# A change to a kernel

A Trainium2 kernel in raw Bass. Each change is traced through the code before it is run; then its result is given, and at the end why.

## The inputs

From the reference program:

~~~python
kernel_name = 'mk_adj_resnorm_d4_adj_r2_b09a2d'
~~~

The reference program's inputs, by name, type and shape:

~~~text
x: float32 [1354, 128]
adj: float32 [1354, 1354]
L0_gnn_Wq: float32 [1024, 128]
L0_gnn_Wk: float32 [1024, 128]
L0_gnn_Wv: float32 [1024, 128]
L0_gnn_Wo: float32 [128, 1024]
L1_gnn_W: float32 [128, 128]
L1_gnn_b: float32 [128]
L2_gnn_kernel: float32 [128, 128]
L2_gnn_bias: float32 [128]
L3_gnn_v_node_feats: float32 [4096, 128]
L3_gnn_uv_W1: float32 [128, 128]
L3_gnn_uv_b1: float32 [128]
L3_gnn_uv_W2: float32 [128, 128]
L3_gnn_uv_b2: float32 [128]
L3_gnn_uv_W3: float32 [128, 128]
L3_gnn_uv_b3: float32 [128]
L3_gnn_vu_W1: float32 [128, 128]
L3_gnn_vu_b1: float32 [128]
L3_gnn_vu_W2: float32 [128, 128]
L3_gnn_vu_b2: float32 [128]
L3_gnn_vu_W3: float32 [128, 128]
L3_gnn_vu_b3: float32 [128]
~~~

## The kernel

This version passes the check below. Parts that the changes do not touch are left out, as marked.

~~~python
from contextlib import ExitStack
import concourse.bass as bass
from concourse import mybir
F32 = mybir.dt.float32
BF16 = mybir.dt.bfloat16
ALU = mybir.AluOpType
ACT = mybir.ActivationFunctionType
AX = mybir.AxisListType
N = 1354
D = 128
H = 8
P = 128
T = -(-N // P)
NPAD = T * P
KROWS = -(-N // T)
NKEYS = [KROWS if t < N - T * (KROWS - 1) else KROWS - 1 for t in range(T)]
RP = [min(P, N - P * i) for i in range(T)]
G = N * D
SCALE = float(D) ** -0.5
EPS = 1e-5
HG = 4
NG = D // HG
CW = [452, 452, 450]
C0 = [0, 452, 904]
MW = 452
M0 = [0, 451, 902]
# ... lines 27 to 33 stand in the diff
MAXROWS = ZROWS + PARTS
ALLROWS = MAXROWS + PARTS
V1 = H + 1
RING = 6
# ... lines 38 to 57 stand in the diff
PROPS = [("x", (0,), "silu"), ("out", (0,), "silu"), ("x", (1,), "relu"),
         ("x", UV, "leaky"), ("out", VU, "leaky"), ("out", UV, "leaky"), ("out", VU, "leaky"), ("out", UV, "leaky")]
# ... lines 60 to 62 left out
def build(nc, x, adj, wqkv, wo, weights, biases, out):
    ctx = ExitStack()
    with ctx:
        def sem(name):
            return ctx.enter_context(nc.semaphore(name))
        def sb(name, shape, dt):
# ... lines 69 to 87 stand in the diff
        avg = sb("avg", [P, P], F32)
        EBSZ = MULS * 452
        QSZ, KSZ = 2 * HG * NPAD // 2, 2 * HG * N // 2
        RSZ = RING * HG * 452
        arena = sb("arena", [P, EBSZ + QSZ + KSZ + RSZ], F32)
        EB0, Q0, K0, R0 = 0, EBSZ, EBSZ + QSZ, EBSZ + QSZ + KSZ
        def carve(at, shape, rows=P, dt=F32):
            size = 1
            for n in shape:
                size *= n
            words = size if dt == F32 else size // 2
            v = arena[0:rows, at:at + words]
            if dt != F32:
                v = v.bitcast(dt)
            if len(shape) == 1:
                return v
            names = "abcd"[: len(shape)]
            return v.rearrange(f"p ({' '.join(names)}) -> p {' '.join(names)}",
                               **{k: n for k, n in zip(names, shape)})
        ebias = carve(EB0, [MULS, 452])
        q_sb = carve(Q0, [2, HG, NPAD], P, BF16)
        k_sb = carve(K0, [2, HG, N], P, BF16)
        ring = carve(R0, [RING, HG, 452])
        x_nat = carve(EB0, [T, D])
# ... lines 112 to 122 stand in the diff
        rsum = [carve(at + P * i, [P]) for i in range(2)]; at += 2 * P
        z_sb = carve(at, [N]); at += N
        mid = [carve(at + N * i, [N]) for i in range(2)]; at += 2 * N
        leak = carve(at, [N]); at += N
        out_sb = carve(at, [NPAD]); at += NPAD
# ... lines 128 to 138 stand in the diff
        wt_ready = sem("wt_ready")
        wt_read = sem("wt_read")
# ... lines 141 to 152 left out
        brow_step = sem("brow_step")
        brow_copied = sem("brow_copied")
        bb_ready = sem("bb_ready")
        eb_sum = sem("eb_sum")
        eb_ready = sem("eb_ready")
# ... lines 158 to 164 stand in the diff
        split_step = sem("split_step")
        st_ready = sem("st_ready")
        exps_done = sem("exps_done")
        adds_done = sem("adds_done")
        sbexp_done = sem("sbexp_done")
        mults_done = sem("mults_done")
# ... lines 171 to 176 stand in the diff
        ot_ready = sem("ot_ready")
        ot_read = sem("ot_read")
# ... lines 179 to 195 left out
        block = ctx.enter_context(nc.Block())
        N_ADJ = 3
# ... lines 198 to 215 stand in the diff
                sp.dma_start(adj_nat[i % 2][0:RP[i], 0:N], adj[P * i:P * i + RP[i], :]).then_inc(adj_loaded[i % 2], 16)
            for i in range(2):
                load_adj(i)
            for i in range(T):
                r = RP[i]
# ... lines 221 to 232 left out
            def load_qk(g, par):
                for b in range(PARTS):
                    sp.dma_start(q_sb[24 * b:24 * b + 24, par, :, 0:N],
                                 qk_parts[0].rearrange("k h g -> (k h) g")[:, bass.ds(g * (HG * N), HG * N)]
                                 .rearrange("r (a n) -> r a n", a=HG)).then_inc(qk_loaded[par], 16)
                    for a in range(PARTS):
                        sp.dma_start(k_sb[24 * b + 8 * a:24 * b + 8 * a + 8, par, :, :].rearrange("r a n -> r (a n)"),
                                     qk_parts[1, b, :, bass.ds(g * (HG * N), HG * N)]).then_inc(qk_loaded[par], 16)
            def load_v(g, par):
                src = v_rows[bass.ds(g * (HG * N * V1), HG * N * V1)].rearrange("(a m) -> a m", a=HG)
                full = (KROWS - 1) * T * V1
# ... lines 244 to 253 stand in the diff
                    sp.dma_start(att[:, bass.ds(g * (HG * N) + (a * N + C0[c]), CW[c])],
                                 o_sb[32 * a:32 * a + V1, q % 2, 0:CW[c]]).then_inc(o_stored[q % 2], 16)
            sp.wait_ge(fill, 4)
# ... lines 257 to 259 left out
            load_v(1, 1)
            for i in range(2, T):
# ... lines 262 to 281 stand in the diff
                store(g, NC * par + 2, 2, it * (2 * NC) + (NC * par + 3))
                if more_qk:
                    sp.wait_ge(pv_done, it * (2 * STEPS) + STEPS * (par + 1))
                    load_v(g + 2, par)
            with sp.Fori(0, NG // 2 - 1) as it:
                group(it, 0, True, True)
                group(it, 1, True, True)
            group(NG // 2 - 1, 0, False, True)
# ... lines 290 to 300 stand in the diff
            sp.dma_start(out[full:N, :], nat[KROWS - 1:KROWS, 0, :]).then_inc(out_stored, 16)
            sp.wait_ge(out_stored, 32)
        @block.gpsimd
        def _(pool):
            nc.gpsimd.memset(ident[:], 0.0).then_inc(s_ident, 1)
            pool.wait_ge(s_ident, 1)
            nc.gpsimd.affine_select(out=ident[:], in_=ident[:], compare_op=ALU.not_equal, fill=1.0, base=0,
                                    pattern=[[-1, P]], channel_multiplier=1).then_inc(s_ident, 1)
            for e in range(2 * T):
                r = RP[e // 2]
                pool.wait_ge(rem1_ready, e + 1)
                nc.gpsimd.tensor_copy(parts[e % 2][0:r, 1, :], rem[e % 2][0:r, :]).then_inc(part2_ready, 1)
# ... lines 313 to 320 stand in the diff
                for u in range(2 * STEPS):
                    if kind(u) == MUL:
# ... lines 323 to 338 stand in the diff
                    s = 3 * i + w
                    src = ps[0:r, 2 * (s % 4):2 * (s % 4) + 2, :].rearrange("p b n -> p (b n)")
# ... lines 341 to 356 left out
            for i in range(T):
                for b, (t0, nt) in enumerate(TB):
                    n = N_ADJ * i + b
                    act.wait_ge(adjt_ready, n + 1)
                    nc.scalar.activation(adjT[0:KROWS, t0:t0 + nt, P * i:P * i + RP[i]],
                                         ps[0:KROWS, n % 6, :].rearrange("p (t n) -> p t n", n=P)[:, 0:nt, 0:RP[i]],
                                         ACT.Copy).then_inc(adjt_read, 1)
            for m in range(MULS):
                act.wait_ge(eb_sum, m + 1)
                s = [s for s in range(STEPS) if kind(s) == MUL][m]
                e = ebias[0:NKEYS[s % T], m, 0:CW[s // T]]
# ... lines 368 to 389 stand in the diff
                act.wait_ge(o_stored[q % 2], it * (64 * NC) + (64 * (q // 2) + 16))
                nc.scalar.activation(o_sb[0:96 + V1, q % 2, 0:CW[q % NC]], ps[0:96 + V1, PV_BANK, 0:CW[q % NC]],
                                     ACT.Copy).then_inc(o_copied, 1)
# ... lines 393 to 396 left out
            def body(it, last):
                for xx in range(2 * STEPS):
# ... lines 399 to 401 left out
                    if u < 2 * STEPS or not last:
                        exps(it, u)
                    if u - 1 < 2 * STEPS or not last:
                        sbexps(it, u - 1)
# ... lines 406 to 411 stand in the diff
                    act.wait_ge(ot_ready, n + 1)
                    nc.scalar.activation(oT[:, 4 * b:4 * b + 4, P * i:P * i + RP[i]],
                                         ps[:, n % 6, :].rearrange("p (h n) -> p h n", n=P)[:, :, 0:RP[i]],
                                         ACT.Copy).then_inc(ot_read, 1)
            def norm(k):
                def std(c):
                    act.wait_ge(var_ready, NC * k + c + 1)
                    nc.scalar.activation(sq[:, C0[c]:C0[c] + CW[c]], ps[:, 7, 0:CW[c]], ACT.Sqrt, bias=epst[:]).then_inc(std_ready, 1)
# ... lines 420 to 455 left out
        def _(dve):
            def third(e):
                r = RP[e // 2]
                dve.wait_ge(part2_ready, e + 1)
                nc.vector.tensor_tensor(parts[e % 2][0:r, 2, :], rem[e % 2][0:r, :], parts[e % 2][0:r, 1, :],
                                        ALU.subtract).then_inc(part3_ready, 1)
            nc.vector.memset(v_out[0][:, :, H:V1], 1.0)
# ... lines 463 to 470 stand in the diff
            nc.vector.memset(k_sb[96:128, :, :, :], 1.0).then_inc(fill, 1)
# ... lines 472 to 480 stand in the diff
                dve.wait_ge(proj_read, 3 * i + w + 1)
                nc.vector.tensor_tensor(rem[e % 2][0:r, :], rem[e % 2][0:r, :], parts[e % 2][0:r, 0, :],
                                        ALU.subtract).then_inc(rem1_ready, 1)
# ... lines 484 to 486 left out
            nc.vector.memset(negmax[:], 0.0).then_inc(pv_clear, 1)
            dve.wait_ge(pv_clear, 1)
            for i in range(T):
                dve.wait_ge(adj_loaded[i % 2], 16 * (i // 2 + 1))
# ... lines 491 to 504 stand in the diff
                c, t = divmod(s, T)
                dve.wait_ge(bb_ready, c + 1)
                nc.vector.scalar_tensor_tensor(out=ebias[0:NKEYS[t], m, 0:CW[c]], in0=adjT[0:NKEYS[t], t, C0[c]:C0[c] + CW[c]],
# ... lines 508 to 574 stand in the diff
                o = o_nat[i % 3]
                if i >= 2:
                    dve.wait_ge(on_ready, i - 1)
                nc.vector.reciprocal(rsum[i % 2][0:r, :], o[0:r, H, :]).then_inc(rsum_ready, 1)
                dve.wait_ge(rsum_ready, i + 1)
                nc.vector.tensor_tensor(o[0:r, 0:H, :], o[0:r, 0:H, :], rsum[i % 2][0:r, :].unsqueeze(1).to_broadcast([r, H, P]),
                                        ALU.mult).then_inc(on_ready, 1)
            def norm(k, layer_chunk):
# ... lines 583 to 588 left out
                for c in range(NC):
                    cs = slice(C0[c], C0[c] + CW[c])
                    y = layer_chunk(c)
                    nc.vector.tensor_tensor(z_sb[:, cs], y, xT[:, cs], ALU.add).then_inc(z_ready, 1)
                for c in range(NC):
                    cs = slice(C0[c], C0[c] + CW[c])
                    dve.wait_ge(mean_ready, NC * k + c + 1)
                    nc.vector.tensor_tensor(cen[:, cs], z_sb[:, cs], ps[:, 5 + c % 2, 0:CW[c]], ALU.subtract).then_inc(cen_ready, 1)
                for c in range(NC):
                    close(c)
            def projected(c):
# ... lines 600 to 606 stand in the diff
            for k, (src, layers, fn) in enumerate(PROPS):
                for st, c in wave(len(layers)):
# ... lines 609 to 611 left out
                    if fn == "leaky":
                        cs = slice(C0[c], C0[c] + CW[c])
                        dst = out_sb if st == len(layers) else mid[st - 1]
                        dve.wait_ge(act_done, dense)
                        nc.vector.scalar_tensor_tensor(out=dst[:, cs], in0=leak[:, cs], scalar=0.01, in1=leak[:, cs],
                                                       op0=ALU.mult, op1=ALU.max).then_inc(leaky_done, 1)
                        lk += 1
                if k in NORM_AFTER:
# ... lines 620 to 622 left out
                    norm(NORM_AFTER[k], lambda c: out_sb[:, C0[c]:C0[c] + CW[c]])
# ... lines 624 to 661 stand in the diff
                    if n >= 6:
                        pe.wait_ge(adjt_read, n - 5)
                    for t in range(t0, t0 + nt):
                        last = nc.tensor.transpose(ps[0:KROWS, n % 6, P * (t - t0):P * (t - t0) + RP[i]], cols[:, t, :],
                                                   ident[0:RP[i], 0:RP[i]])
                    last.then_inc(adjt_ready, 1)
            pe.wait_ge(bmax_ready, T)
            nc.tensor.transpose(ps[:, 6, 0:P], negmax[:], ident[:]).then_inc(brow_ready, 1)
            pe.wait_ge(brow_copied, 16 * PARTS * (1 + 2 * HG))
            pe.wait_ge(adjt_read, N_ADJ * T)
# ... lines 672 to 719 stand in the diff
                    pe.wait_ge(v_loaded[par], it * 32 + 32)
                if t == 0:
                    pe.wait_ge(o_copied, it * (2 * NC) + (u // T + 1))
# ... lines 723 to 761 stand in the diff
                        pe.wait_ge(ot_read, n - 5)
                    for h in range(4):
                        last = nc.tensor.transpose(ps[:, n % 6, P * h:P * h + RP[i]], o_nat[i % 3][0:RP[i], 4 * b + h, :],
# ... lines 765 to 770 stand in the diff
                    last = nc.tensor.matmul(dst, woT[:, h, :], oT[:, h, C0[c]:C0[c] + CW[c]], start=(h == 0), stop=(h == H - 1))
                last.then_inc(y_ready, 1)
# ... lines 773 to 786 left out
            def naturals(k, src):
                cols = src[:, 0:T * KROWS].rearrange("p (m t) -> p t m", t=T)
                for b, (t0, nt) in enumerate(TB):
                    for t in range(t0, t0 + nt):
                        last = nc.tensor.transpose(ps[0:KROWS, 5 + b, P * (t - t0):P * (t - t0) + D], cols[:, t, :], ident[:])
# ... lines 792 to 796 left out
            for k, (src, layers, fn) in enumerate(PROPS):
# ... lines 798 to 804 left out
                for st, c in wave(len(layers)):
                    cs = slice(C0[c], C0[c] + CW[c])
                    if st == 0:
                        if k and c == 0:
                            pe.wait_ge(agg_read, NC * k)
                        for t in range(T):
                            if c == 0 and t in (0, 4, 8):
                                pe.wait_ge(nat_read, NC * k + t // 4 + 1)
                            last = nc.tensor.matmul(ps[:, c, 0:CW[c]], nat[0:KROWS, t, :], adjT[0:KROWS, t, cs],
# ... lines 814 to 833 left out
    before = sum(NC * len(layers) for _, layers, _ in PROPS[:k])
# ... lines 835 to 846 left out
_WEIGHTS = ["L1_gnn_W", "L2_gnn_kernel"] + [f"L3_gnn_{d}_W{i}" for d in ("uv", "vu") for i in (1, 2, 3)]
_BIASES = ["L1_gnn_b", "L2_gnn_bias"] + [f"L3_gnn_{d}_b{i}" for d in ("uv", "vu") for i in (1, 2, 3)]
def kernel(**inputs):
# ... lines 850 to 854 left out
    def arg(name):
        a = np.ascontiguousarray(inputs[name])
        arrays["in_" + name] = a
        return nc.dram_tensor("in_" + name, a.shape, mybir.dt.from_np(a.dtype), kind="ExternalInput").ap()
    x, adj = arg("x"), arg("adj")
    wqkv = [arg("L0_gnn_W" + n) for n in "qkv"]
    wo = arg("L0_gnn_Wo")
    weights = [arg(n) for n in _WEIGHTS]
    biases = [arg(n) for n in _BIASES]
# ... lines 864 to 867 left out
~~~

## The check

Each version is built for the chip and then run in the instruction-level simulator with its race detector on. The run must end, and the outputs must be finite and agree with the reference within bounds. A version can fail by a data race, a semaphore race, a deadlock, NaN or inf, wrong values, a read of memory that it has not written, or a refusal by the build. The simulator fills memory that was never written with NaN and refuses most reads of bytes that still belong to an earlier tile.

## Change 1, to the kernel above

~~~diff
--- before.py
+++ after.py
@@ -27,7 +27,8 @@
 NC = len(CW)
 STEPS = NC * T
 PAIRS = HG * T * NC // 2
-SLOTS = PAIRS + 1
+BATCHES = [(0, 4), (4, 4), (8, T - 8)]
+SLOTS = PAIRS + len(BATCHES)
 PARTS = 3
 SROWS = PARTS * PARTS * H
 ZROWS = 96
@@ -38,20 +39,55 @@
 LAG = 4
 ACT_LEAD = RING
 DVE_LEAD = RING
-S_FIRST, S_LAST = 2, 30
-ADD, MUL = "a", "m"
-KIND = "".join(ADD if s in (0, 1, 4, 7, 10, 13, 16, 19, 22, 26, 31, 32) else MUL for s in range(STEPS))
-PAIRS_AT = [0] * STEPS
-for _s in range(S_FIRST, S_LAST + 1):
-    _n = S_LAST + 1 - S_FIRST
-    PAIRS_AT[_s] = (_s + 1 - S_FIRST) * PAIRS // _n - (_s - S_FIRST) * PAIRS // _n
-PAIR_FROM = [sum(PAIRS_AT[:s]) for s in range(STEPS)]
+AHEAD = 17
+ADD, MUL, PE = "a", "m", "p"
+KIND = "aammammammammammammammammmammmmaa"
+assert len(KIND) == STEPS
+A_PAIRS, P_PAIRS = 0, 4
+STEP_PAIRS = {ADD: A_PAIRS, PE: P_PAIRS}
+_fixed = sum(STEP_PAIRS.get(x, 0) for x in KIND)
+_rest = PAIRS - _fixed
+_muls = KIND.count(MUL)
+PAIRS_IN = []
+for _s, _k in enumerate(KIND):
+    _m = KIND[:_s].count(MUL)
+    PAIRS_IN.append(STEP_PAIRS[_k] if _k != MUL else (_m + 1) * _rest // _muls - _m * _rest // _muls)
+PASS_PAIRS = [PAIRS_IN[(w - AHEAD) % STEPS] for w in range(STEPS)]
+PAIR_FROM = [sum(PASS_PAIRS[:w]) for w in range(STEPS + 1)]
+BATCH_END = [next(w for w in range(STEPS + 1) if 2 * PAIR_FROM[w] >= (i + n) * HG * NC) for i, n in BATCHES]
 ADDS = KIND.count(ADD)
+EXPS = STEPS - ADDS
 MULS = KIND.count(MUL)
+PLANS = {ADD: ["0123V", "01P23V", "0P12P3V"], MUL: ["0123V", "01P23V", "0P12P3V", "0P1P2P3V", "0P1P2P3PV"],
+         PE: ["0123V", "01P23V", "0P12P3V", "0P1P2P3V", "0P1P2P3PV"]}
+def slot_of(z):
+    g, w = divmod(z, STEPS)
+    return 0 if z == 0 else SLOTS * g + PAIR_FROM[w] + sum(w > e for e in [0] + BATCH_END[:-1]) - 1
+def batch_before(z):
+    g, w = divmod(z, STEPS)
+    if z and w == 0:
+        return len(BATCHES) * g - 1
+    return len(BATCHES) * g + BATCH_END.index(w) if w in BATCH_END else None
+def plan(u, maxing):
+    p = 9
+    items = []
+    for x in PLANS[kind(u)][PAIRS_IN[u % STEPS]]:
+        if x != "P":
+            items.append(x)
+        elif maxing:
+            p += 1
+            items.append(p)
+    return items
 def adds_before(u):
     return u // STEPS * ADDS + KIND[: u % STEPS].count(ADD)
 def muls_before(u):
     return u // STEPS * MULS + KIND[: u % STEPS].count(MUL)
+def exps_before(u):
+    return u // STEPS * (STEPS - ADDS) + (u % STEPS - KIND[: u % STEPS].count(ADD))
+def slot(u):
+    return u % (2 * STEPS) % RING
+def last_user(u):
+    return next(v for v in range(u - 1, u - 2 * RING - 1, -1) if slot(v) == slot(u))
 def kind(u):
     return KIND[u % STEPS]
 UV, VU = (2, 3, 4), (5, 6, 7)
@@ -69,19 +105,17 @@
             return ctx.enter_context(nc.sbuf_tensor(name, shape, dt))
         qk_parts = nc.dram_tensor("qk_parts", [2, PARTS, H, G], BF16, kind="Internal").ap()
         v_rows = nc.dram_tensor("v_rows", [G * V1], F32, kind="Internal").ap()
+        x_cols = nc.dram_tensor("x_cols", [D, N], F32, kind="Internal").ap()
         att = nc.dram_tensor("att", [V1, G], F32, kind="Internal").ap()
         adjT = sb("adjT", [P, T, N], F32)
-        xT = sb("xT", [P, NPAD], F32)
-        woT = sb("woT", [P, H, D], F32)
-        wts = sb("wts", [P, 8, D], F32)
-        bia = sb("bia", [P, 8], F32)
         ident = sb("ident", [P, P], F32)
+        ident2 = sb("ident2", [P, P], F32)
         v_sb = sb("v_sb", [P, 2, HG, T * V1], F32)
-        o_sb = sb("o_sb", [P, 2, 512], F32)
+        o_sb = sb("o_sb", [P, 2, 452], F32)
         maxes = sb("maxes", [P, 2 * PAIRS], F32)
         negmax = sb("negmax", [P, P], F32)
-        rowrem = sb("rowrem", [HG * T, P], F32)
-        rowparts = sb("rowparts", [HG * T, PARTS, P], BF16)
+        rowrem = sb("rowrem", [16, P], F32)
+        rowparts = sb("rowparts", [16, len(BATCHES), PARTS, P], BF16)
         biasrow = sb("biasrow", [PARTS, NPAD], BF16)
         ones3 = sb("ones3", [PARTS, KROWS], BF16)
         epst = sb("epst", [P, 1], F32)
@@ -112,11 +146,12 @@
         wT = carve(EB0 + T * D, [3, 1024])
         rem = [carve(EB0 + T * D + 3072 + 1024 * i, [1024]) for i in range(2)]
         assert T * D + 3072 + 2048 <= EBSZ
-        w_nat = carve(R0, [4, H, D])
-        parts = [carve(R0 + 4096 + 1536 * i, [PARTS, 1024], P, BF16) for i in range(2)]
-        v_out = [carve(R0 + 4096 + 3072, [P, V1]), carve(EB0 + T * D + 5120, [P, V1])]
+        w_nat = carve(R0, [3, H, D])
+        parts = [carve(R0 + 3072 + 1536 * i, [PARTS, 1024], P, BF16) for i in range(2)]
+        v_out = [carve(R0 + 6144, [P, V1]), carve(EB0 + T * D + 5120, [P, V1])]
+        xT0 = carve(R0 + 6144 + P * V1, [NPAD])
         adj_nat = [carve(R0 + NPAD * i, [NPAD]) for i in range(2)]
-        assert 4096 + 3072 + P * V1 <= RSZ and T * D + 5120 + P * V1 <= EBSZ and 2 * NPAD <= 4096
+        assert 6144 + P * V1 + NPAD <= RSZ and T * D + 5120 + P * V1 <= EBSZ and 2 * NPAD <= 3072
         at = 0
         oT = carve(0, [H, N]); at += H * N
         o_nat = [carve(at + V1 * P * i, [V1, P]) for i in range(3)]; at += 3 * V1 * P
@@ -128,11 +163,16 @@
         cen = carve(at, [N]); at += N
         sq = carve(at, [N]); at += N
         nat = carve(at, [T, D]); at += T * D
+        xT = carve(at, [NPAD]); at += NPAD
+        wo_nat = carve(at, [D * H]); at += D * H
+        woT = carve(at, [H, D]); at += H * D
+        wts = carve(at, [8, D]); at += 8 * D
+        bia = carve(at, [8]); at += 8
         assert at <= EBSZ + QSZ + KSZ + RSZ
         ps = ctx.enter_context(nc.psum_tensor("ps", [P, 8, 512], F32))
         ST_BANK, PV_BANK = 4, 7
         s_ident = sem("s_ident")
-        w_loaded = sem("w_loaded")
+        w_loaded = [sem(f"w_loaded{i}") for i in range(3)]
         x_loaded = sem("x_loaded")
         small_loaded = sem("small_loaded")
         fill = sem("fill")
@@ -158,7 +198,7 @@
         pv_clear = sem("pv_clear")
         qk_loaded = [sem(f"qk_loaded{i}") for i in range(2)]
         v_loaded = [sem(f"v_loaded{i}") for i in range(2)]
-        maxrow_loaded = [sem(f"maxrow_loaded{i}") for i in range(2)]
+        maxrow_loaded = [sem(f"maxrow_loaded{i}") for i in range(len(BATCHES))]
         s_ready = sem("s_ready")
         s_read = sem("s_read")
         negmax_ready = sem("negmax_ready")
@@ -171,6 +211,11 @@
         pv_done = sem("pv_done")
         o_copied = sem("o_copied")
         o_stored = [sem(f"o_stored{i}") for i in range(2)]
+        xt_stored = sem("xt_stored")
+        xt_loaded = sem("xt_loaded")
+        wo_loaded = sem("wo_loaded")
+        wot_ready = sem("wot_ready")
+        wot_read = sem("wot_read")
         on_loaded = [sem(f"on_loaded{i}") for i in range(3)]
         rsum_ready = sem("rsum_ready")
         on_ready = sem("on_ready")
@@ -198,18 +243,16 @@
         TB = [(0, 4), (4, 4), (8, T - 8)]
         @block.sync
         def _(sp):
-            sp.dma_start(w_nat[:, 0, :, :], wqkv[0].rearrange("(j h) c -> j h c", h=H)).then_inc(w_loaded, 16)
+            sp.dma_start(w_nat[:, 0, :, :], wqkv[0].rearrange("(j h) c -> j h c", h=H)).then_inc(w_loaded[0], 16)
             sp.dma_start(x_nat[:, 0:T - 1, :], x[0:(T - 1) * P, :].rearrange("(i p) d -> p i d", p=P)).then_inc(x_loaded, 16)
             sp.dma_start(x_nat[0:RP[-1], T - 1, :], x[(T - 1) * P:N, :]).then_inc(x_loaded, 16)
             for w in (1, 2):
-                sp.dma_start(w_nat[:, w, :, :], wqkv[w].rearrange("(j h) c -> j h c", h=H)).then_inc(w_loaded, 16)
-            sp.dma_start(w_nat[:, 3, :, :].rearrange("p h d -> p (h d)"), wo).then_inc(w_loaded, 16)
-            for n in range(8):
-                sp.dma_start(wts[:, n, :], weights[n]).then_inc(small_loaded, 16)
-                sp.dma_start(bia[:, n:n + 1], biases[n].rearrange("(d o) -> d o", o=1)).then_inc(small_loaded, 16)
+                sp.dma_start(w_nat[:, w, :, :], wqkv[w].rearrange("(j h) c -> j h c", h=H)).then_inc(w_loaded[w], 16)
             def load_adj(i):
                 if i == 0:
-                    sp.wait_ge(wt_ready, 11)
+                    sp.wait_ge(wt_ready, 9)
+                    sp.wait_ge(wt_read, 9)
+                    sp.dma_start(x_cols, xT0[:, 0:N]).then_inc(xt_stored, 16)
                 if i >= 2:
                     sp.wait_ge(adjt_ready, N_ADJ * (i - 1))
                     sp.wait_ge(bmax_ready, i - 1)
@@ -244,10 +287,15 @@
                 sp.dma_start(v_sb[0:KROWS - 1, par, :, :],
                              src[:, 0:full].rearrange("a (p x) -> p a x", x=T * V1)).then_inc(v_loaded[par], 16)
                 sp.dma_start(v_sb[KROWS - 1:KROWS, par, :, 0:V1], src[:, full:full + V1].rearrange("(o a) x -> o a x", o=1)).then_inc(v_loaded[par], 16)
-            def maxrows(par):
+            def maxrows(it, beta):
+                gbase, b = divmod(beta, len(BATCHES))
+                i0, n = BATCHES[b]
+                sp.wait_ge(split_step, it * (6 * len(BATCHES)) + (3 * beta + 3))
                 for k in range(PARTS):
-                    sp.dma_start(q_sb[ZROWS + k:ZROWS + k + 1, par, :, :].rearrange("o a (i j) -> o (a i) j", j=P),
-                                 rowparts[:, k, :]).then_inc(maxrow_loaded[par], 16)
+                    for a in range(HG):
+                        row = q_sb[ZROWS + k:ZROWS + k + 1, gbase % 2, a, P * i0:P * (i0 + n)]
+                        sp.dma_start(row.rearrange("o (i j) -> o i j", j=P),
+                                     rowparts[a * n:(a + 1) * n, b, k, :]).then_inc(maxrow_loaded[b], 16)
             def store(g, q, c, cnt):
                 sp.wait_ge(o_copied, cnt + 1)
                 for a in range(HG):
@@ -262,20 +310,19 @@
                 load_adj(i)
             sp.wait_ge(brow_step, 4)
             for k in range(PARTS):
-                sp.dma_start(biasrow[k:k + 1, :].rearrange("o (i j) -> o i j", j=P), rowparts[0:T, k, :]).then_inc(brow_copied, 16)
+                sp.dma_start(biasrow[k:k + 1, :].rearrange("o (i j) -> o i j", j=P), rowparts[0:T, 0, k, :]).then_inc(brow_copied, 16)
                 for par in range(2):
                     for a in range(HG):
                         sp.dma_start(q_sb[MAXROWS + k:MAXROWS + k + 1, par, a, :].rearrange("o (i j) -> o i j", j=P),
-                                     rowparts[0:T, k, :]).then_inc(brow_copied, 16)
-            sp.wait_ge(split_step, 3)
-            maxrows(0)
+                                     rowparts[0:T, 0, k, :]).then_inc(brow_copied, 16)
+            maxrows(0, 0)
             def group(it, par, more_qk, more_max):
                 g = it * 2 + par
                 for c in range(NC - 1):
+                    maxrows(it, 3 * par + c + 1)
                     store(g, NC * par + c, c, it * (2 * NC) + (NC * par + c + 1))
                 if more_max:
-                    sp.wait_ge(split_step, it * 6 + (3 * par + 6))
-                    maxrows(1 - par)
+                    maxrows(it, 3 * par + 3)
                 if more_qk:
                     sp.wait_ge(st_ready, it * (2 * HG * STEPS) + HG * STEPS * (par + 1))
                     load_qk(g + 2, par)
@@ -290,11 +337,17 @@
             group(NG // 2 - 1, 1, False, False)
             for i in range(2):
                 sp.wait_ge(o_stored[i], 64 * (NG // 2) * NC + 16)
+            sp.wait_ge(xt_stored, 16)
+            sp.dma_start(wo_nat, wo).then_inc(wo_loaded, 16)
             for i in range(T):
                 if i >= 3:
                     sp.wait_ge(ot_ready, 2 * (i - 2))
                 sp.dma_start(o_nat[i % 3][0:RP[i], :, :],
                              att[:, P * P * i:P * P * i + P * RP[i]].rearrange("h (r j) -> r h j", j=P)).then_inc(on_loaded[i % 3], 16)
+            sp.dma_start(xT[:, 0:N], x_cols).then_inc(xt_loaded, 16)
+            for n in range(8):
+                sp.dma_start(wts[:, n, :], weights[n]).then_inc(small_loaded, 16)
+                sp.dma_start(bia[:, n:n + 1], biases[n].rearrange("(d o) -> d o", o=1)).then_inc(small_loaded, 16)
             sp.wait_ge(nat_read, NC * (len(PROPS) + 1))
             full = (KROWS - 1) * T
             sp.dma_start(out[0:full, :].rearrange("(p t) d -> p t d", t=T), nat[0:KROWS - 1, :, :]).then_inc(out_stored, 16)
@@ -313,8 +366,8 @@
             pool.wait_ge(eb_ready, MULS)
             def mults(it, u):
                 c, t = divmod(u % STEPS, T)
-                pool.wait_ge(exps_done, it * (2 * HG * MULS) + HG * (muls_before(u) + 1))
-                w = ring[0:NKEYS[t], u % RING, :, 0:CW[c]]
+                pool.wait_ge(exps_done, it * (2 * HG * EXPS) + HG * (exps_before(u) + 1))
+                w = ring[0:NKEYS[t], slot(u), :, 0:CW[c]]
                 e = ebias[0:NKEYS[t], muls_before(u % STEPS), 0:CW[c]].unsqueeze(1).to_broadcast([NKEYS[t], HG, CW[c]])
                 nc.gpsimd.tensor_tensor(w, w, e, ALU.mult).then_inc(mults_done, 1)
             with pool.Fori(0, NG // 2) as it:
@@ -323,16 +376,15 @@
                         mults(it, u)
         @block.scalar
         def _(act):
-            for b in range(11):
+            for b in range(9):
                 act.wait_ge(wt_ready, b + 1)
-                if b < 8:
-                    dst = wT[:, b // 2, 512 * (b % 2):512 * (b % 2) + 512] if b < 6 else \
-                        woT[:, 4 * (b - 6):4 * (b - 6) + 4, :].rearrange("p h d -> p (h d)")
+                if b < 3:
+                    a = 512 * b
+                    w = min(512, N - a)
+                    nc.scalar.activation(xT0[:, a:a + w], ps[:, b % 8, 0:w], ACT.Copy).then_inc(wt_read, 1)
+                else:
+                    dst = wT[:, (b - 3) // 2, 512 * ((b - 3) % 2):512 * ((b - 3) % 2) + 512]
                     nc.scalar.activation(dst, ps[:, b % 8, :], ACT.Copy).then_inc(wt_read, 1)
-                else:
-                    a = 512 * (b - 8)
-                    w = min(512, N - a)
-                    nc.scalar.activation(xT[:, a:a + w], ps[:, b % 8, 0:w], ACT.Copy).then_inc(wt_read, 1)
             for i in range(T):
                 r = RP[i]
                 for w in range(3):
@@ -368,22 +420,21 @@
                 nc.scalar.activation(e, e, ACT.Exp).then_inc(eb_ready, 1)
             def exps(it, u):
                 c, t = divmod(u % STEPS, T)
-                slot = u % RING
                 if kind(u) == ADD:
                     return
-                if u >= RING or not isinstance(it, int) or it > 0:
-                    act.wait_ge(pv_done, it * (2 * STEPS) + (u - RING + 1))
+                if last_user(u) >= 0 or not isinstance(it, int) or it > 0:
+                    act.wait_ge(pv_done, it * (2 * STEPS) + (last_user(u) + 1))
                 for a in range(HG):
                     j = HG * u + a
                     act.wait_ge(st_ready, it * (2 * HG * STEPS) + (j + 1))
-                    nc.scalar.activation(ring[0:NKEYS[t], slot, a, 0:CW[c]], ps[0:NKEYS[t], ST_BANK + j % 3, 0:CW[c]],
+                    nc.scalar.activation(ring[0:NKEYS[t], slot(u), a, 0:CW[c]], ps[0:NKEYS[t], ST_BANK + j % 3, 0:CW[c]],
                                          ACT.Exp).then_inc(exps_done, 1)
             def sbexps(it, u):
                 if kind(u) != ADD:
                     return
                 c, t = divmod(u % STEPS, T)
                 act.wait_ge(adds_done, it * (2 * HG * ADDS) + HG * (adds_before(u) + 1))
-                w = ring[0:NKEYS[t], u % RING, :, 0:CW[c]]
+                w = ring[0:NKEYS[t], slot(u), :, 0:CW[c]]
                 nc.scalar.activation(w, w, ACT.Exp).then_inc(sbexp_done, 1)
             def copy_sums(it, q):
                 act.wait_ge(pv_done, it * (2 * STEPS) + T * (q + 1))
@@ -406,6 +457,10 @@
             with act.Fori(0, NG // 2 - 1) as it:
                 body(it, False)
             body(NG // 2 - 1, True)
+            for b in range(2):
+                act.wait_ge(wot_ready, b + 1)
+                nc.scalar.activation(woT[:, 4 * b:4 * b + 4, :].rearrange("p h d -> p (h d)"), ps[:, 6 + b, :],
+                                     ACT.Copy).then_inc(wot_read, 1)
             for i in range(T):
                 for b in range(2):
                     n = 2 * i + b
@@ -463,8 +518,7 @@
             nc.vector.memset(v_out[1][:, :, H:V1], 1.0)
             nc.vector.memset(avg[:], 1.0 / D)
             nc.vector.memset(epst[:], EPS)
-            nc.vector.memset(ones3[:], 1.0)
-            nc.vector.memset(xT[:, N:NPAD], 0.0).then_inc(fill, 1)
+            nc.vector.memset(ones3[:], 1.0).then_inc(fill, 1)
             nc.vector.memset(q_sb[0:64, :, :, N:NPAD], 0.0)
             nc.vector.memset(q_sb[64:96, :, :, :], 0.0).then_inc(fill, 1)
             nc.vector.memset(k_sb[64:96, :, :, :], 0.0)
@@ -472,9 +526,13 @@
             nc.vector.memset(v_sb[:], 0.0).then_inc(fill, 1)
             for i in range(2):
                 nc.vector.memset(o_sb[:, i, :], 0.0).then_inc(o_stored[i], 16)
-            dve.wait_ge(wt_ready, 11)
+            for b in range(len(BATCHES)):
+                nc.vector.memset(rowparts[:, b, :, :], 0.0).then_inc(maxrow_loaded[b], 16)
+            dve.wait_ge(wt_ready, 9)
             for i in range(2):
                 nc.vector.memset(adj_nat[i][:, N:NPAD], 0.0).then_inc(fill, 1)
+            dve.wait_ge(s_ident, 2)
+            nc.vector.tensor_scalar(ident2[:], ident[:], 2.0, None, ALU.mult).then_inc(fill, 1)
             for e in range(2 * T):
                 i, w = divmod(e, 2)
                 r = RP[i]
@@ -491,14 +549,14 @@
                 nc.vector.tensor_reduce(negmax[0:RP[i], i:i + 1], adj_nat[i % 2][0:RP[i], 0:N], op=ALU.max,
                                         axis=AX.X, negate=True).then_inc(bmax_ready, 1)
             dve.wait_ge(brow_ready, 1)
-            nc.vector.tensor_scalar(rowparts[0:T, 0, :], ps[0:T, 6, 0:P], 2.0, None, ALU.mult).then_inc(brow_step, 1)
+            nc.vector.tensor_scalar(rowparts[0:T, 0, 0, :], ps[0:T, 6, 0:P], 2.0, None, ALU.mult).then_inc(brow_step, 1)
             dve.wait_ge(brow_step, 1)
-            nc.vector.scalar_tensor_tensor(out=rowrem[0:T, :], in0=ps[0:T, 6, 0:P], scalar=2.0, in1=rowparts[0:T, 0, :],
+            nc.vector.scalar_tensor_tensor(out=rowrem[0:T, :], in0=ps[0:T, 6, 0:P], scalar=2.0, in1=rowparts[0:T, 0, 0, :],
                                            op0=ALU.mult, op1=ALU.subtract).then_inc(brow_step, 1)
             dve.wait_ge(brow_step, 2)
-            nc.vector.tensor_copy(rowparts[0:T, 1, :], rowrem[0:T, :]).then_inc(brow_step, 1)
+            nc.vector.tensor_copy(rowparts[0:T, 0, 1, :], rowrem[0:T, :]).then_inc(brow_step, 1)
             dve.wait_ge(brow_step, 3)
-            nc.vector.tensor_tensor(rowparts[0:T, 2, :], rowrem[0:T, :], rowparts[0:T, 1, :], ALU.subtract).then_inc(brow_step, 1)
+            nc.vector.tensor_tensor(rowparts[0:T, 0, 2, :], rowrem[0:T, :], rowparts[0:T, 0, 1, :], ALU.subtract).then_inc(brow_step, 1)
             dve.wait_ge(v_stored[1], 16 * len(range(1, T, 2)))
             dve.wait_ge(adjt_read, N_ADJ * T)
             for m, s in enumerate(s for s in range(STEPS) if kind(s) == MUL):
@@ -508,67 +566,68 @@
                                                scalar=2.0, in1=ps[0:NKEYS[t], c, 0:CW[c]], op0=ALU.mult,
                                                op1=ALU.add).then_inc(eb_sum, 1)
             nc.vector.memset(ps[:, PV_BANK, :], 0.0).then_inc(o_copied, 1)
-            def max_pair(it, gbase, p):
-                sl = SLOTS * gbase + p
-                b = 2 * (sl % 2)
+            def max_pair(it, z, p):
+                sl = slot_of(z) + p
+                col = 2 * (PAIR_FROM[z % STEPS] + p)
                 dve.wait_ge(s_ready, it * (2 * SLOTS) + (sl + 1))
-                nc.vector.tensor_reduce(maxes[:, 2 * p:2 * p + 2], ps[:, b:b + 2, 0:MW], op=ALU.max,
+                nc.vector.tensor_reduce(maxes[:, col:col + 2], ps[:, 2 * (sl % 2):2 * (sl % 2) + 2, 0:MW], op=ALU.max,
                                         axis=AX.X).then_inc(s_read, 1)
-            def group_max(it, gbase):
-                dve.wait_ge(s_read, it * (2 * SLOTS) + (SLOTS * gbase + PAIRS))
-                nc.vector.tensor_reduce(negmax[:, 0:HG * T], maxes[:].rearrange("p (x c) -> p x c", c=NC), op=ALU.max, axis=AX.X,
-                                        negate=True).then_inc(negmax_ready, 1)
-            def split_max(it, gbase, first=False):
-                sl = SLOTS * gbase + PAIRS
-                src = ps[0:HG * T, 2 * (sl % 2), 0:P]
+            def batch_max(it, z):
+                beta = batch_before(z + 1)
+                if beta is None:
+                    return
+                i0, n = BATCHES[beta % 3]
+                dve.wait_ge(s_read, it * (2 * SLOTS) + (slot_of(z) + PASS_PAIRS[z % STEPS]))
+                nc.vector.tensor_reduce(negmax[:, 0:HG * n].rearrange("p (a i) -> p i a", i=n),
+                                        maxes[:, HG * NC * i0:HG * NC * (i0 + n)].rearrange("p (i a c) -> p i a c", a=HG, c=NC),
+                                        op=ALU.max, axis=AX.X, negate=True).then_inc(negmax_ready, 1)
+            def split_max(it, z, sl):
+                beta = batch_before(z)
+                gbase, b = divmod(beta, len(BATCHES))
+                n = HG * BATCHES[b][1]
+                src = ps[0:n, 2 * (sl % 2), 0:P]
                 dve.wait_ge(s_ready, it * (2 * SLOTS) + (sl + 1))
-                if first:
+                if isinstance(it, int) and it == 0 and beta == 0:
                     dve.wait_ge(brow_copied, 16 * PARTS * (1 + 2 * HG))
-                else:
-                    dve.wait_ge(maxrow_loaded[(gbase - 1) % 2], it * 48 + 48 * ((gbase - 1) // 2 + 1))
-                nc.vector.tensor_copy(rowparts[:, 0, :], src).then_inc(split_step, 1)
-                dve.wait_ge(split_step, it * 6 + (3 * gbase + 1))
-                nc.vector.tensor_tensor(rowrem[:], src, rowparts[:, 0, :], ALU.subtract).then_inc(s_read, 1)
+                dve.wait_ge(maxrow_loaded[b], it * 384 + (192 * gbase + 16))
+                nc.vector.tensor_copy(rowparts[0:n, b, 0, :], src).then_inc(split_step, 1)
+                dve.wait_ge(split_step, it * (6 * len(BATCHES)) + (3 * beta + 1))
+                nc.vector.tensor_tensor(rowrem[0:n, :], src, rowparts[0:n, b, 0, :], ALU.subtract).then_inc(s_read, 1)
                 dve.wait_ge(s_read, it * (2 * SLOTS) + (sl + 1))
-                nc.vector.tensor_copy(rowparts[:, 1, :], rowrem[:]).then_inc(split_step, 1)
-                dve.wait_ge(split_step, it * 6 + (3 * gbase + 2))
-                nc.vector.tensor_tensor(rowparts[:, 2, :], rowrem[:], rowparts[:, 1, :], ALU.subtract).then_inc(split_step, 1)
-            for p in range(PAIRS):
-                max_pair(0, 0, p)
-            group_max(0, 0)
-            split_max(0, 0, True)
+                nc.vector.tensor_copy(rowparts[0:n, b, 1, :], rowrem[0:n, :]).then_inc(split_step, 1)
+                dve.wait_ge(split_step, it * (6 * len(BATCHES)) + (3 * beta + 2))
+                nc.vector.tensor_tensor(rowparts[0:n, b, 2, :], rowrem[0:n, :], rowparts[0:n, b, 1, :],
+                                        ALU.subtract).then_inc(split_step, 1)
             def add_bias(it, u, a):
                 c, t = divmod(u % STEPS, T)
-                if a == 0 and (u >= RING or not isinstance(it, int) or it > 0):
-                    dve.wait_ge(pv_done, it * (2 * STEPS) + (u - RING + 1))
+                if a == 0 and (last_user(u) >= 0 or not isinstance(it, int) or it > 0):
+                    dve.wait_ge(pv_done, it * (2 * STEPS) + (last_user(u) + 1))
                 j = HG * u + a
                 dve.wait_ge(st_ready, it * (2 * HG * STEPS) + (j + 1))
                 nc.vector.scalar_tensor_tensor(
-                    out=ring[0:NKEYS[t], u % RING, a, 0:CW[c]], in0=adjT[0:NKEYS[t], t, C0[c]:C0[c] + CW[c]],
+                    out=ring[0:NKEYS[t], slot(u), a, 0:CW[c]], in0=adjT[0:NKEYS[t], t, C0[c]:C0[c] + CW[c]],
                     scalar=2.0, in1=ps[0:NKEYS[t], ST_BANK + j % 3, 0:CW[c]], op0=ALU.mult,
                     op1=ALU.add).then_inc(adds_done, 1)
-            def step(it, u, maxing):
-                s = u % STEPS
-                nxt = u // STEPS + 1
-                pairs = list(range(PAIR_FROM[s], PAIR_FROM[s] + PAIRS_AT[s])) if maxing else []
-                for a in range(HG):
-                    if a % 2 == 0 and pairs:
-                        max_pair(it, nxt, pairs.pop(0))
-                    if kind(u) == ADD:
-                        add_bias(it, u, a)
-                for p in pairs:
-                    max_pair(it, nxt, p)
-                if maxing and s == S_LAST:
-                    group_max(it, nxt)
-                if maxing and s == S_LAST + 1:
-                    split_max(it, nxt)
+            def step(it, u, maxing, scoring=True):
+                z = u + AHEAD
+                for x in plan(u, maxing) if scoring else [p + 10 for p in range(PASS_PAIRS[z % STEPS])]:
+                    if not isinstance(x, str):
+                        max_pair(it, z, x - 10)
+                    elif x != "V" and kind(u) == ADD:
+                        add_bias(it, u, int(x))
+                if maxing:
+                    batch_max(it, z)
+                if batch_before(z) is not None and (maxing or z == 2 * STEPS):
+                    split_max(it, z, slot_of(z) + (PASS_PAIRS[z % STEPS] if maxing else 0))
+            for u in range(-AHEAD, 0):
+                step(0, u, True, False)
             for u in range(DVE_LEAD):
                 step(0, u, True)
             with dve.Fori(0, NG // 2 - 1) as it:
                 for xx in range(2 * STEPS):
                     step(it, xx + DVE_LEAD, True)
             for u in range(DVE_LEAD, 2 * STEPS):
-                step(NG // 2 - 1, u, u < STEPS)
+                step(NG // 2 - 1, u, u + AHEAD < 2 * STEPS)
             for i in range(T):
                 r = RP[i]
                 dve.wait_ge(on_loaded[i % 3], 16 * (i // 3 + 1))
@@ -600,7 +659,9 @@
                 dve.wait_ge(y_ready, c + 1)
                 return ps[:, 6 + c % 2, 0:CW[c]] if c < 2 else ps[:, 0, 0:CW[c]]
             dve.wait_ge(y_ready, 1)
+            dve.wait_ge(xt_loaded, 16)
             nc.vector.memset(out_sb[:, N:NPAD], 0.0)
+            nc.vector.memset(xT[:, N:NPAD], 0.0)
             norm(0, projected)
             dense = 0
             lk = 0
@@ -624,38 +685,38 @@
         @block.tensor
         def _(pe):
             pe.wait_ge(s_ident, 2)
-            pe.wait_ge(w_loaded, 64)
-            pe.wait_ge(x_loaded, 32)
-            for b in range(11):
+            for b in range(9):
+                if b == 0:
+                    pe.wait_ge(x_loaded, 32)
+                elif b % 2 == 1 and b >= 3:
+                    pe.wait_ge(w_loaded[(b - 3) // 2], 16)
                 if b >= 8:
                     pe.wait_ge(wt_read, b - 7)
                 for q in range(4):
-                    if b < 6:
-                        src = w_nat[:, b // 2, 4 * (b % 2) + q, :]
-                    elif b < 8:
-                        src = w_nat[:, 3, :, :].rearrange("p h d -> p (h d)").rearrange("p (j h) -> p h j", h=H)[:, 4 * (b - 6) + q, :]
-                    elif 4 * (b - 8) + q < T:
-                        src = x_nat[0:RP[4 * (b - 8) + q], 4 * (b - 8) + q, :]
+                    if b >= 3:
+                        src = w_nat[:, (b - 3) // 2, 4 * ((b - 3) % 2) + q, :]
+                    elif 4 * b + q < T:
+                        src = x_nat[0:RP[4 * b + q], 4 * b + q, :]
                     else:
                         continue
                     r = src.shape[0]
                     last = nc.tensor.transpose(ps[:, b % 8, P * q:P * q + r], src, ident[0:r, 0:r])
                 last.then_inc(wt_ready, 1)
-            pe.wait_ge(wt_read, 11)
+            pe.wait_ge(wt_read, 9)
             for i in range(T):
                 for w in range(3):
                     s = 3 * i + w
                     if s >= 4:
                         pe.wait_ge(proj_read, s - 3)
                     for h in range(2):
-                        last = nc.tensor.matmul(ps[0:RP[i], 2 * (s % 4) + h, :], xT[:, P * i:P * i + RP[i]],
+                        last = nc.tensor.matmul(ps[0:RP[i], 2 * (s % 4) + h, :], xT0[:, P * i:P * i + RP[i]],
                                                 wT[:, w, 512 * h:512 * h + 512], start=True, stop=True)
                     last.then_inc(proj_ready, 1)
             pe.wait_ge(proj_read, 3 * T)
             for i in range(T):
                 pe.wait_ge(adj_loaded[i % 2], 16 * (i // 2 + 1))
                 if i == 0:
-                    pe.wait_ge(fill, 6)
+                    pe.wait_ge(fill, 7)
                 cols = adj_nat[i % 2][0:RP[i], 0:T * KROWS].rearrange("p (m t) -> p t m", t=T)
                 for b, (t0, nt) in enumerate(TB):
                     n = N_ADJ * i + b
@@ -672,48 +733,54 @@
             for c in range(NC):
                 nc.tensor.matmul(ps[0:KROWS, c, 0:CW[c]], ones3[:], biasrow[:, C0[c]:C0[c] + CW[c]], start=True,
                                  stop=True).then_inc(bb_ready, 1)
-            def score_pair(it, gbase, p):
+            def score_pair(it, z, p):
+                gbase, w = divmod(z, STEPS)
                 par = gbase % 2
-                sl = SLOTS * gbase + p
+                sl = slot_of(z) + p
                 if not (isinstance(it, int) and it == 0 and sl < 2):
                     pe.wait_ge(s_read, it * (2 * SLOTS) + (sl - 1))
-                if p == 0:
+                if w == 0 and p == 0:
                     pe.wait_ge(qk_loaded[par], it * 192 + 192 * (gbase // 2 + 1))
                 for e in range(2):
-                    a, rest = divmod(2 * p + e, T * NC)
-                    i, c = divmod(rest, NC)
+                    i, rest = divmod(2 * (PAIR_FROM[w] + p) + e, HG * NC)
+                    a, c = divmod(rest, NC)
                     last = nc.tensor.matmul(ps[:, 2 * (sl % 2) + e, 0:MW], q_sb[0:ZROWS, par, a, P * i:P * i + P],
                                             k_sb[0:ZROWS, par, a, M0[c]:M0[c] + MW], start=True, stop=True)
                 last.then_inc(s_ready, 1)
-            def turn_max(it, gbase):
-                sl = SLOTS * gbase + PAIRS
+            def turn_max(it, z, sl):
                 pe.wait_ge(s_read, it * (2 * SLOTS) + (sl - 1))
-                pe.wait_ge(negmax_ready, it * 2 + (gbase + 1))
+                pe.wait_ge(negmax_ready, it * (2 * len(BATCHES)) + (batch_before(z) + 1))
                 nc.tensor.transpose(ps[:, 2 * (sl % 2), 0:P], negmax[:], ident[:]).then_inc(s_ready, 1)
             def scores(it, u, a):
                 s = u % STEPS
                 par = u // STEPS % 2
                 c, t = divmod(s, T)
                 rows = MAXROWS if kind(u) == MUL else ALLROWS
-                if s == 0 and a == 0:
-                    pe.wait_ge(maxrow_loaded[par], it * 48 + 48 * (u // (2 * STEPS) + 1))
+                if t == 0 and a == 0:
+                    pe.wait_ge(maxrow_loaded[c], it * 384 + (192 * (u // STEPS + 1) + 16))
                 j = HG * u + a
                 jb = j - 3
                 if jb >= 0 or not isinstance(it, int) or it > 0:
                     ub = jb // HG
-                    if kind(ub) == MUL:
-                        pe.wait_ge(exps_done, it * (2 * HG * MULS) + (HG * muls_before(ub) + jb % HG + 1))
+                    if kind(ub) != ADD:
+                        pe.wait_ge(exps_done, it * (2 * HG * EXPS) + (HG * exps_before(ub) + jb % HG + 1))
                     else:
                         pe.wait_ge(adds_done, it * (2 * HG * ADDS) + (HG * adds_before(ub) + jb % HG + 1))
-                nc.tensor.matmul(ps[0:NKEYS[t], ST_BANK + j % 3, 0:CW[c]],
-                                 k_sb[0:rows, par, a, t:t + T * (NKEYS[t] - 1) + 1:T],
-                                 q_sb[0:rows, par, a, C0[c]:C0[c] + CW[c]], start=True, stop=True).then_inc(st_ready, 1)
+                bank = ps[0:NKEYS[t], ST_BANK + j % 3, 0:CW[c]]
+                last = nc.tensor.matmul(bank, k_sb[0:rows, par, a, t:t + T * (NKEYS[t] - 1) + 1:T],
+                                        q_sb[0:rows, par, a, C0[c]:C0[c] + CW[c]], start=True, stop=kind(u) != PE)
+                if kind(u) == PE:
+                    last = nc.tensor.matmul(bank, ident2[0:NKEYS[t], 0:NKEYS[t]], adjT[0:NKEYS[t], t, C0[c]:C0[c] + CW[c]],
+                                            start=False, stop=True)
+                last.then_inc(st_ready, 1)
             def values(it, u):
                 s = u % STEPS
                 par = u // STEPS % 2
                 c, t = divmod(s, T)
                 if kind(u) == MUL:
                     pe.wait_ge(mults_done, it * (2 * MULS) + (muls_before(u) + 1))
+                elif kind(u) == PE:
+                    pe.wait_ge(exps_done, it * (2 * HG * EXPS) + HG * (exps_before(u) + 1))
                 else:
                     pe.wait_ge(sbexp_done, it * (2 * ADDS) + (adds_before(u) + 1))
                 if s == 0:
@@ -723,39 +790,40 @@
                 r = NKEYS[t]
                 for a in range(HG):
                     last = nc.tensor.matmul(ps[32 * a:32 * a + V1, PV_BANK, 0:CW[c]], v_sb[0:r, par, a, V1 * t:V1 * t + V1],
-                                            ring[0:r, u % RING, a, 0:CW[c]], start=(t == 0), stop=(t == T - 1))
+                                            ring[0:r, slot(u), a, 0:CW[c]], start=(t == 0), stop=(t == T - 1))
                 last.then_inc(pv_done, 1)
             def step(it, u, maxing, scoring, with_values):
-                s = u % STEPS
-                nxt = u // STEPS + 1
-                pairs = list(range(PAIR_FROM[s], PAIR_FROM[s] + PAIRS_AT[s])) if maxing else []
-                for a in range(HG):
-                    if a % 2 == 0 and pairs:
-                        score_pair(it, nxt, pairs.pop(0))
-                    if scoring:
-                        scores(it, u, a)
-                if with_values:
-                    values(it, u - LAG)
-                for p in pairs:
-                    score_pair(it, nxt, p)
-                if maxing and s == S_LAST + 1:
-                    turn_max(it, nxt)
+                z = u + AHEAD
+                for x in plan(u, maxing):
+                    if not isinstance(x, str):
+                        score_pair(it, z, x - 10)
+                    elif x == "V":
+                        if with_values:
+                            values(it, u - LAG)
+                    elif scoring:
+                        scores(it, u, int(x))
+                if batch_before(z) is not None and (maxing or z == 2 * STEPS):
+                    turn_max(it, z, slot_of(z) + (PASS_PAIRS[z % STEPS] if maxing else 0))
             pe.wait_ge(eb_sum, MULS)
             pe.wait_ge(brow_step, 2)
-            for p in range(PAIRS):
-                score_pair(0, 0, p)
-            turn_max(0, 0)
+            for u in range(-AHEAD, 0):
+                step(0, u, True, False, False)
             for u in range(LAG):
                 step(0, u, True, True, False)
             with pe.Fori(0, NG // 2 - 1) as it:
                 for xx in range(2 * STEPS):
                     step(it, xx + LAG, True, True, True)
             for u in range(LAG, 2 * STEPS + LAG):
-                step(NG // 2 - 1, u, u < STEPS, u < 2 * STEPS, True)
+                step(NG // 2 - 1, u, u + AHEAD < 2 * STEPS, u < 2 * STEPS, True)
+            pe.wait_ge(wo_loaded, 16)
+            pe.wait_ge(o_copied, NC * NG + 1)
+            for b in range(2):
+                for h in range(4):
+                    last = nc.tensor.transpose(ps[:, 6 + b, P * h:P * h + P],
+                                               wo_nat.rearrange("p (j h) -> p h j", h=H)[:, 4 * b + h, :], ident[:])
+                last.then_inc(wot_ready, 1)
             for i in range(T):
                 pe.wait_ge(on_ready, i + 1)
-                if i == 0:
-                    pe.wait_ge(o_copied, NC * NG + 1)
                 for b in range(2):
                     n = 2 * i + b
                     if n >= 6:
@@ -765,6 +833,7 @@
                                                    ident[0:RP[i], 0:RP[i]])
                     last.then_inc(ot_ready, 1)
             pe.wait_ge(ot_read, 2 * T)
+            pe.wait_ge(wot_read, 2)
             for c in range(NC):
                 dst = ps[:, 6 + c % 2, 0:CW[c]] if c < 2 else ps[:, 0, 0:CW[c]]
                 for h in range(H):
~~~

### Trace

1. Hunks in the diff's order.
- Constants: `BATCHES`, `SLOTS` 67 to 69, `KIND` string, `AHEAD = 17`, `PAIRS_IN`, `PASS_PAIRS`, `PAIR_FROM`, `BATCH_END`, `slot_of`, `batch_before`, `plan`, `last_user`.
- Allocation: `xT`, `woT`, `wts`, `bia` move into the arena; new `xT0`, `wo_nat`, `ident2`, DRAM `x_cols`; smaller `o_sb`; `rowparts` per batch.
- Semaphores: `w_loaded` per weight, three `maxrow_loaded`, `xt_*`, `wo_*`, `wot_*`.
- SP: weights, x round trip, `maxrows(it, beta)`, tail loads.
- Pool and ACT: `exps_before`, `slot(u)`, nine startup copies, `woT` copies.
- DVE: memsets, `max_pair`, `batch_max`, `split_max`, `step`.
- PE: startup, `score_pair`, `turn_max`, `scores`, `values`, `step`, `woT` transposes in banks 6 and 7.

2. Sizes. T = 11, STEPS = 33, PAIRS = 66, NG = 32. `KIND` has adds at 0, 1, 4, 7, 10, 13, 16, 19, 22, 26, 31, 32, the old set: 12 adds, 21 muls, no `PE`. A mul step gets floor(22(m+1)/7) - floor(22m/7) pairs, so 3, and 4 at steps 11, 21, 30. Each add step gets `A_PAIRS` = 0. `PLANS[MUL]` has five entries and entry n holds n `P`s, so the indexing closes.

3. `PASS_PAIRS[w] = PAIRS_IN[(w - AHEAD) % STEPS]`. For w = 0 the index is (-17) % 33 = 16, an add, so 0 pairs. w = 1 and 2 have 3 each, w = 3 has 0, w = 4 has 3, w = 5 has 4. `PAIR_FROM` reaches 22 at 11, 25 at 12, 47 at 25, 50 at 26, 66 at 33. The thresholds 24, 48, 66 give `BATCH_END` = [12, 26, 33].

4. Do slots collide? z = 1 starts at 0. z = 12 starts at 25, its pairs take 25 to 27, its turn takes 28, and z = 13 starts at 28 + 2 - 1 = 29. z = 26 uses 51 to 53 and turn 54; z = 27 starts at 55. z = 32 uses 65 to 67, z = 33 turns at 68, z = 34 starts at 69. The numbering is dense and DVE uses the same function, so `s_ready` and `s_read` agree.

5. Batch data. At z = 11 `batch_max` waits `s_read` >= 22 + 3 = 25, so 50 columns are written and 0:48 are read. The pair order is i, a, c, which matches `p (i a c)`. Output column a*n + i matches `rowparts[a * n:(a + 1) * n, ...]`. `negmax` is rewritten only after `split_max` has waited for the earlier transpose. This closes.

6. Does `scores` wait for the right batch? Each batch adds 3 * 4 * 16 = 192, after 16 from the DVE memset. Group 0 waits 208 per chunk. Chunk 0 ends at column 451, within batch 0; chunk 1 ends at 903, within batch 1 (to 1023); chunk 2 ends at 1353. Batches split at u = -5, 9, 16, before uses at u = 0, 11, 22. SP's `store` for chunk 0 needs values up to step 10, which PE issues at u = 14, before `maxrows` for batch 2 is needed at 22. No cycle appears.

7. Ring slots: 66 % 6 = 0, so `slot(u)` = u % 6 and `last_user(u)` = u - 6. The wait `last_user(u) + 1` equals the old u - 5. It closes.

8. Who orders q and k loads against their readers? `load_qk` writes `q_sb[24 * b:24 * b + 24, par, :, 0:N]` and `k_sb` rows 0 to 71, incrementing `qk_loaded[par]`: 3 + 9 DMAs, 192. The only PE wait on it is in `score_pair`:
`if w == 0 and p == 0:` / `pe.wait_ge(qk_loaded[par], it * 192 + 192 * (gbase // 2 + 1))`.
Is that branch ever taken? `score_pair` is called only from `step` for integer items of `plan(u, maxing)`. w = 0 requires u + 17 ≡ 0 mod 33, so u ≡ 16. `KIND[16]` is an add with 0 pairs, so the plan is `"0123V"` with no integer item. First trip: u = -17, z = 0, no call. Next: u = 16, z = 33, no call. Loop trip: u = 49, z = 66, no call. The wait is never emitted. The first pairs of every group come at w = 1, where the condition is false.

9. Could another wait cover the loads? Group 0 pairs begin at u = -16 after `brow_copied`, `adjt_read`, `bb_ready` work, `eb_sum` and `brow_step`. None is a completion of a `load_qk` DMA. The `brow_copied` DMAs write rows 99 to 101, other transfers. The Trainium skill (DMA page) states that two DMAs through one engine are not ordered and that only the full completion count shows the data landed. So SP's issue order does not help.

10. Middle trip, group 2 in buffer 0: SP waits `st_ready` >= 132 at it = 0, meaning u = 32 is done, then issues `load_qk(2, 0)`. PE reaches z = 67 at u = 50 and reads `q_sb[0:ZROWS, 0, ...]` and `k_sb[0:ZROWS, 0, ...]`. `s_read` counts earlier bank reads only. `maxrow_loaded` for group 2 follows these scores. `v_loaded` at u = 66 is later and belongs to other DMAs. The PE code from `score_pair` through the loop is fully printed, so no hidden wait sits there. The DMA writes and matmul reads of the same SBUF bytes are unordered.

11. Remaining places. Arena tail: oT 10832, o_nat 3456, rsum 256, z 1354, mid 2708, leak 1354, out_sb 1408, cen and sq 2708, nat 1408, xT 1408, wo_nat 1024, woT 1024, wts 1024, bia 8: 29972 words, under 9492 + 5632 + 5416 + 10848 = 31388. Startup: 6144 + 1152 + 1408 = 8704 <= 10848; 2816 <= 3072. Both asserts hold.

12. `fill` counts ones3, q, k, v, two adj pads, ident2 = 7, matching PE's wait. `x_cols` is stored after `wt_read` 9 and reloaded after `xt_stored` 16. The `woT` transposes in banks 6 and 7 follow `o_copied` = 97, after the last PV copy. The DVE memset of `xT[:, N:NPAD]` touches columns that the reload does not. No build refusal or deadlock is found.

13. Weighing: the lost `qk_loaded` wait exists on every schedule and is met at the first score pair of group 0, again for each later group. Late data could instead show as NaN or wrong scores, but the missing order itself is certain and the race detector is on. The forecast is a data race on `q_sb` and `k_sb`.

Verdict before the run: it fails with a data race (chance of passing: 4 in 100).

### Result

The version failed with a data race.

~~~text
RaceCondition: Single-core race (core 0)
READ(arena) without proper synchronization with prior op WRITE(arena) that updates qk_loaded0 to 224, but this READ only waited on qk_loaded0 >= 0. The prior op is SDMA packets on HWDGE queue of SP (qSPDynamicHW) engines 0,1,2,3,4,5,6,7 (#206 on engine 0).
Prior Instruction I-391 :  SP DMACopy out=[dt.bfloat16@arena_set+30248:[[62776, 8], [1, 5416]], R64[SP_bcreg0_lo:SP_bcreg0_hi]] in=[dt.bfloat16@qk_parts_set:R[SP_tmp_389][[173312, 8], [1, 5416]], R64[SP_bcreg0_lo:SP_bcreg0_hi]] queue=qSPDynamicHW mode=Copy oob_is_err=True cce_op=AluOpType.bypass single_packet=False ant_dge_precooked=True  update:S[qk_loaded0]+=16
Current Instruction I-7066 :  PE Matmult wait:S[s_read]>=R[PE_tmp_7063] out=[dt.float32@ps_set:[[4096, 128], [1, 452]]] in=[dt.bfloat16@arena_set+30248:[[62776, 96], [1, 452]], dt.bfloat16@arena_set+18984:[[62776, 96], [1, 128]]] start_tensor_calc=True stop_tensor_calc=True tile_size=(128, 128) tile_position=(0, 0) 
  Fi
~~~

## Trying a fix

Step 8 found this. The matmul I-7066 reads `arena` at bf16 offsets 30248 (`k_sb`) and 18984 (`q_sb`): the first pair of group 2, at z = 67. The 224 on `qk_loaded0` is 192 + 32, the second DMA of `load_qk(2, 0)`. The wait must follow the first pair, wherever its pass step lies.

~~~diff
--- before.py
+++ after.py
@@ -740,5 +740,5 @@
                 if not (isinstance(it, int) and it == 0 and sl < 2):
                     pe.wait_ge(s_read, it * (2 * SLOTS) + (sl - 1))
-                if w == 0 and p == 0:
+                if PAIR_FROM[w] + p == 0:
                     pe.wait_ge(qk_loaded[par], it * 192 + 192 * (gbase // 2 + 1))
                 for e in range(2):
~~~

`PAIR_FROM[w] + p` is 0 only at w = 1, p = 0, so each group waits once before its first read. Group 2 waits for 384, and its load needs only `st_ready` 132, reached at u = 32, before PE waits at u = 50; group 3 needs 264 from u = 65, before u = 83. No cycle appears. The next load of a buffer follows its scores, so no count is passed early. A hidden second fault in the large change remains the main risk. Chance of passing: 85 in 100.

The patched version passed the check.

The run bears the patch out: the simulator's check passes, and nothing was run on a chip. The patch cures the fault by restoring the wait before each group's first pair, for both parities. It gives up neither the batches nor the earlier passes. The try said that the load needs only `st_ready` 132; SP also reaches it only behind its earlier stores and `maxrows(it, 3)`, whose split comes at u = 28. These too lie before u = 50, so there is still no cycle. The printed code shows no other place with the same slip.

## Why change 1 failed

A matmul that reads what a DMA writes must be ordered after all of that DMA's writes, and the direct way is a wait for its full completion count; the Trainium skill's DMA page is the source. The kernel before the change kept this with `if p == 0:`, where p counted through the whole group, so every group's first pair waited. A chip is exposed too. No printed wait reaches that count, and PE's `maxrow_loaded[1]` wait at u = 44, which does count DMAs issued after `load_qk(2, 0)`, cannot replace it: each of those DMAs covers four partitions and so uses at most four engines, while the reported write uses engines 0 to 7. Stale values on a chip: not run.

The trace in hindsight. The forecast was right. Steps 8 and 10 decided it. Step 13 says of the lost wait that it is "met at the first score pair of group 0"; the reported write belongs to group 2, since its count exceeds group 0's 192. The group 0 claim in steps 9 and 13 also rested on left-out lines, as group 0's `load_qk` call is not printed, and the message shows no race there. The same holds for group 1, which step 13 counts among the later groups. Step 9 also went too far in ruling out SP's issue order: a completion increment lands after every earlier write of its engine, so a wait for a later DMA can order an earlier one on the engines that they share. Such an increment may have ordered the startup loads through `adj_loaded` or `brow_copied`; that is likely at best. The other counts recompute: 69 slots, batch ends 12, 26, 33, and the arena total 31388, half of the message's stride 62776. No second fault was named, and none appeared in the patched version.

To carry over. When a schedule table decides how many items a step issues, and a wait hangs on the first item of a named step, compute that step's count: at zero the wait vanishes. Tie the wait to the first item of the group instead.
